# A change to a kernel

A Trainium2 kernel in raw Bass. Each change is traced through the code before it is run; then its result is given, and at the end why.

## The kernel

This version passes the check below. Lines that stand in the diff are not repeated here, as marked.

~~~python
import concourse.bass as bass
from concourse import mybir
from contextlib import ExitStack
def cond_resid_kernel(nc: bass.Bass, a, out):
    f32, f32r = mybir.dt.float32, mybir.dt.float32r
    ALU, ACT, AX = mybir.AluOpType, mybir.ActivationFunctionType, mybir.AxisListType
    B, C, L = a["x"].shape
    GROUP = a["W0"].shape[0]
    TAPS = a["W0"].shape[1] // C
# ... lines 10 to 53 stand in the diff
        m_pair = sb("m_pair", [C, 2, C], f32r)
        m_saved = nc.dram_tensor("m_saved", [ODD, C, 2, C], f32).ap()
# ... lines 56 to 72 stand in the diff
        total = [sb(f"total{l}", [B, 1]) for l in range(2)]
# ... lines 74 to 94 stand in the diff
        small_loaded = sem("small_operands_loaded")
# ... lines 96 to 108 stand in the diff
        h2_ready = sem("hidden2_in_sbuf")
        score_done = sem("scores_in_psum")
        top_ready = sem("score_maximum_negated")
        exp_ready = sem("exponentials_ready")
        share_ready = sem("one_over_their_sum")
        att_ready = sem("attention_ready")
        diag_ready = sem("attention_on_diagonal")
        att_t_done = sem("attention_transposed_in_psum")
        att_t_ready = sem("attention_transposed_in_sbuf")
        mix_done = sem("mix_half_in_psum")
        mix_copied = sem("mix_half_in_sbuf")
        bias_l_done = sem("layer_bias_in_psum")
# ... lines 121 to 144 stand in the diff
        m_done = sem("middle_matrix_in_psum")
        m_ready = sem("middle_matrix_in_sbuf")
# ... lines 147 to 166 stand in the diff
        def halves(tile, half):
            return tile[:, half * PH // 2:(half + 1) * PH // 2, :]
        block = ctx.enter_context(nc.Block())
# ... lines 170 to 182 stand in the diff
            def spread_m(b, slot):
                sp.wait_ge(m_stored, DMA * (b + 1))
                for q in range(PH):
# ... lines 186 to 303 stand in the diff
                act.dma_start(expert[l][:, :, :], a[f"e{l}"].rearrange("k r c -> r k c")
                              ).then_inc(experts_loaded, DMA)
            act.wait_ge(small_loaded, DMA)
            for l in range(2):
# ... lines 308 to 314 stand in the diff
                                     ).then_inc(h2_ready, 1)
            for l in range(2):
                act.wait_ge(top_ready, l + 1)
                nc.scalar.activation(att[l][:, :], early[2 + l][0:B, 0:K], ACT.Exp, bias=top[l][:, :],
                                     accum_out=total[l][:, :]).then_inc(exp_ready, 1)
            for l in range(2):
                for n in range(2):
                    act.wait_ge(mix_done, 2 * l + n + 1)
                    nc.scalar.copy(mix[l][:, :, :].rearrange("p b k -> p (b k)")[:, n * N:(n + 1) * N],
                                   early[2 + n]).then_inc(mix_copied, 1)
            act.wait_ge(bias_l_done, 2)
# ... lines 326 to 385 stand in the diff
                        if k == 0:
                            wait(dve, m_done, b)
                        else:
                            dve.wait_ge(mix_ready[l], K * b + k)
                        nc.vector.scalar_tensor_tensor(mixed[l][:, :], expert[l][:, k, :],
                                                       mix[l][:, b, k:k + 1],
                                                       ident[:, :] if k == 0 else mixed[l][:, :],
# ... lines 393 to 453 stand in the diff
                for h in range(2):
                    ks = slice(h * K // 2, (h + 1) * K // 2)
                    nc.vector.tensor_tensor(vec_part[:, :, ks], mix[l][:, :, ks],
# ... lines 457 to 463 stand in the diff
                nc.vector.tensor_tensor(to[:, :], to[:, :], bias_l[:, l, :], ALU.add
                                        ).then_inc(vec_summed, 1)
# ... lines 466 to 549 stand in the diff
                for g in range(G):
                    for part, x in ((0, x1_hi), (0, x1_lo), (1, x1_hi)):
                        for q in range(PH):
                            mm = nc.tensor.matmul(tile[:, q, :], m_rows[rows_of(q), slot, g, part, :],
# ... lines 554 to 567 stand in the diff
                nc.tensor.matmul(early[l][:, 0:B], w0[l][:, :], cond_t[:, :], start=True, stop=True
                                 ).then_inc(h1_done, 1)
            for l in range(2):
                nc.tensor.matmul(early[2 + l][:, 0:B], cw[l][:, :], cond_t[:, :], start=True, stop=True
                                 ).then_inc(ctx_done, 1)
            for l in range(2):
                pe.wait_ge(h1_ready, l + 1)
                nc.tensor.matmul(early[l][:, 0:B], w1[l][:, :], h1[l][:, :], start=True, stop=True
                                 ).then_inc(h2_done, 1)
            pe.wait_ge(ident_ready, 1)
            pe.wait_ge(rows_loaded, 2 * DMA)
            pe.wait_ge(ctx_ready, 2)
            for l in range(2):
                pe.wait_ge(h2_ready, l + 1)
# ... lines 582 to 593 stand in the diff
                                    ).then_inc(att_t_done, 1)
            pe.wait_ge(exp_ready, 2)
            for l in range(2):
                pe.wait_ge(diag_ready, l + 1)
# ... lines 598 to 606 stand in the diff
                                 start=True, stop=True).then_inc(bias_l_done, 1)
            def expert_vectors(l):
                w, vector = ((expert_t, bias1), (expert[1], carried))[l]
                for k in range(K):
                    mm = nc.tensor.matmul(vec_ps[:, k // (K // 2), k % (K // 2) * B:][:, 0:B],
                                          w[:, k, :], vector[:, :], start=True, stop=True)
                mm.then_inc(vec_done, 1)
            pe.wait_ge(bias4_all, 1)
            pe.wait_ge(bias_l_ready, 1)
            pe.wait_ge(expert_t_loaded, DMA)
            expert_vectors(0)
            pe.wait_ge(mix_copied, 4)
            middle_matrix(0, banks[1])
            middle(0, 0, banks[0])
# ... lines 621 to 646 stand in the diff
    from concourse.bass_utils import run_bass_kernel_spmd
    def grouped(w):
        out_c, in_c, k = w.shape
        return w.reshape(out_c // in_c, in_c, in_c, k).transpose(2, 3, 0, 1).reshape(in_c, -1)
    v = {n: np.asarray(x) for n, x in inputs.items()}
    laid = {
        "x": v["x"],
        "W0": grouped(v["L0_cond_weight"]), "W1": grouped(v["L3_cond_weight"]),
        "e0": v["L1_cond_weight"][..., 0], "e1": v["L2_cond_weight"][..., 0].transpose(0, 2, 1),
        "e0_t": v["L1_cond_weight"][..., 0].transpose(0, 2, 1),
    }
    middle = [f"L{l + 1}_cond_" for l in range(2)]
    laid["small"] = np.concatenate(
        [v["cond_128"].T, v["fside_S_0"][:, None], *(v[n + "W0"] for n in middle),
         *(v[n + "W1"] for n in middle), v["L0_cond_c_weight"].T, v["L3_cond_c_weight"].T,
         *(v[n + "W2"] for n in middle), *(v[n + "b0"][:, None] for n in middle),
         *(v[n + "b1"][:, None] for n in middle)], axis=1)
    laid["b2"] = np.stack([v[n + "b2"] for n in middle])[None]
    laid["bias_k"] = np.stack([v[n + "bias_k"] for n in middle], axis=1)
    nc = bacc.Bacc("TRN2", target_bir_lowering=False, num_devices=1)
    arrays, args = {}, {}
    for name, x in laid.items():
        x = np.ascontiguousarray(x)
        arrays[f"in_{name}"] = x
        args[name] = nc.dram_tensor(f"in_{name}", x.shape, mybir.dt.from_np(x.dtype),
                                    kind="ExternalInput").ap()
    out = nc.dram_tensor("out", v["x"].shape, mybir.dt.from_np(v["x"].dtype),
                         kind="ExternalOutput").ap()
    cond_resid_kernel(nc, args, out)
    return run_bass_kernel_spmd(nc, [arrays], core_ids=[0]).results[0]["out"]
~~~

## The check

Each version is built for the chip and then run in the instruction-level simulator with its race detector on. The run must end, and the outputs must be finite and agree with the reference within bounds. A version can fail by a data race, a semaphore race, a deadlock, NaN or inf, wrong values, a read of memory that it has not written, or a refusal by the build. The simulator fills memory that was never written with NaN and refuses most reads of bytes that still belong to an earlier tile.

## Change 1, to the kernel above

~~~diff
--- before.py
+++ after.py
@@ -10,44 +10,26 @@
     G = C // GROUP
     PH = C // GROUP
     N = L // PH
-    BLK = (PH + TAPS - 1) // PH
-    HALO = BLK // 2
-    STRIPS = PH * BLK
+    EDGE = TAPS // 2
     K = a["e0"].shape[0]
     DMA = 16
     ODD = 2
-    out_rows = out.rearrange("b (g c) l -> b c g l", g=G)
-    def of_group(g):
-        return slice(g, G * (GROUP - 1) + g + 1, G)
     def rows_of(n):
         return slice(GROUP * n, GROUP * (n + 1))
-    def by_channel(columns):
-        return columns.rearrange("p (g c) -> p c g", g=G)
     ctx = ExitStack()
     with ctx:
         def sb(name, shape, dt=f32):
             return ctx.enter_context(nc.sbuf_tensor(name, shape, dt))
         def sem(name):
             return ctx.enter_context(nc.semaphore(name))
-        x_in = sb("x_in", [C, ODD, L])
-        x_hi = sb("x_hi", [C, PH // 2, N + 2 * HALO, 2], f32r)
-        x_lo = sb("x_lo", [C, PH // 2, N + 2 * HALO, 2], f32r)
+        x_in = sb("x_in", [C, ODD, L + 2 * EDGE])
         x1_hi = sb("x1_hi", [C, G, N], f32r)
         x1_lo = sb("x1_lo", [C, G, N], f32r)
-        x3_ch = sb("x3_ch", [C, PH, N])
-        x3_ph = sb("x3_ph", [C, G, N])
-        x3_hi = sb("x3_hi", [C, G, N + 2 * HALO], f32r)
-        x3_lo = sb("x3_lo", [C, G, N + 2 * HALO], f32r)
-        x4_ph = sb("x4_ph", [C, G, N])
-        x4_ch = sb("x4_ch", [C, PH, N])
-        x_out = sb("x_out", [C, ODD, L])
-        taps0 = sb("taps0", [C, TAPS, GROUP])
-        w0_hi = sb("w0_hi", [C, STRIPS, PH, GROUP], f32r)
-        w0_lo = sb("w0_lo", [C, STRIPS, PH, GROUP], f32r)
-        band = x_out[:, 1, 0:STRIPS * C].rearrange("r (j g o) -> r j g o", j=STRIPS, g=G)
-        w1_hi = sb("w1_hi", [C, BLK, G, C], f32r)
-        w1_lo = sb("w1_lo", [C, BLK, G, C], f32r)
+        x3 = sb("x3", [C, L + 2 * EDGE])
+        x4 = sb("x4", [C, ODD, G, N])
+        taps = [sb(f"taps{l}", [C, TAPS, G, GROUP]) for l in range(2)]
         expert = [sb(f"expert{l}", [C, K, C]) for l in range(2)]
+        expert_t = sb("expert_t", [C, K, C])
         mix = [sb(f"mix{l}", [C, B, K]) for l in range(2)]
         mixed = [sb(f"mixed{l}", [C, C]) for l in range(2)]
         m_t = sb("m_t", [C, C])
@@ -56,17 +38,18 @@
         m_rows = sb("m_rows", [C, ODD, G, 2, C], f32r)
         bias1 = sb("bias1", [C, B])
         bias_l = sb("bias_l", [C, 2, B])
-        bias4 = sb("bias4", [C, B])
         bias4_ch = sb("bias4_ch", [C, B])
+        bias4_g = sb("bias4_g", [C, G, B])
+        bias4 = sb("bias4", [C, G, B])
         bias3 = sb("bias3", [C, B])
-        bias3_ch = sb("bias3_ch", [C, B])
         carried = sb("carried", [C, B])
-        bias3_now = sb("bias3_now", [C, 1])
-        bias4_now = sb("bias4_now", [C, 1])
+        bias3_now = sb("bias3_now", [C, ODD])
+        bias4_now = sb("bias4_now", [C, ODD, G])
         ident = sb("ident", [C, C])
         ones = sb("ones", [C, C])
-        turn = sb("turn", [C, C])
         in_rank = sb("in_rank", [C, GROUP])
+        in_group = sb("in_group", [C, G])
+        spread = sb("spread", [C, PH, GROUP])
         b2 = sb("b2", [1, 2, K])
         bias_k = sb("bias_k", [K, 2, C])
         top = [sb(f"top{l}", [B, 1]) for l in range(2)]
@@ -74,21 +57,16 @@
         share = [sb(f"share{l}", [B, 1]) for l in range(2)]
         att = [sb(f"att{l}", [B, K]) for l in range(2)]
         att_t = sb("att_t", [K, 2, B])
-        att_diag = [t[0:B, :, :].rearrange("p g n -> p (g n)")[:, 0:B * K] for t in (x4_ph, x4_ch)]
-        expert_t = x3_ph[:, :, :].rearrange("p g n -> p (g n)")[:, 0:K * C].rearrange(
-            "p (k c) -> p k c", k=K)
-        vec_part = x3_ch[:, :, :].rearrange("p q n -> p (q n)")[:, 0:B * K].rearrange(
-            "p (b k) -> p b k", k=K)
-        spare = x3_ph[:, G // 2:, :].rearrange("p g n -> p (g n)")
-        small = spare[:, 0:a["small"].shape[1]]
+        att_diag = [sb(f"att_diag{l}", [B, B, K]) for l in range(2)]
+        vec_part = sb("vec_part", [C, B, K])
+        small = sb("small", list(a["small"].shape))
         columns = iter(range(small.shape[1]))
         def take(width):
             first = [next(columns) for _ in range(width)][0]
             return small[:, first:first + width]
         cond_t, side = take(B), take(1)
         w0, w1, cw, w2, b0, b1 = ([take(width) for l in range(2)] for width in (C, C, C, K, 1, 1))
-        spare = x3_ch[:, PH // 2:, :].rearrange("p q n -> p (q n)")
-        h1, h2 = ([spare[:, (2 * n + l) * B:(2 * n + l + 1) * B] for l in range(2)] for n in range(2))
+        h1, h2 = ([sb(f"h{n}_{l}", [C, B]) for l in range(2)] for n in (1, 2))
         banks = [ctx.enter_context(nc.psum_tensor(f"banks{n}", [C, PH, N], f32)) for n in range(2)]
         early = [banks[1][:, n, :] for n in range(PH)]
         vec_ps = banks[1][:, 0:2, 0:K // 2 * B]
@@ -96,13 +74,11 @@
         rows_loaded = sem("b2_and_bias_k_loaded")
         experts_loaded = sem("experts_loaded")
         expert_t_loaded = sem("transposed_experts_loaded")
-        taps0_loaded = sem("conv1_taps_loaded")
-        taps1_placed = sem("conv4_taps_placed")
-        zeroed = sem("ident_ones_halos_filled")
-        strips_zeroed = sem("conv1_weights_zeroed")
+        taps_loaded = [sem(f"taps{l}_loaded") for l in range(2)]
+        zeroed = sem("ident_ones_edges_filled")
         ident_ready = sem("identity_ready")
-        rank_ready = sem("row_in_group_mask_ready")
-        turn_ready = sem("channel_order_matrix_ready")
+        masks_ready = sem("rank_group_and_spread_masks_ready")
+        taps_ready = sem("taps_with_residual")
         h1_done = sem("hidden1_in_psum")
         h1_ready = sem("hidden1_in_sbuf")
         h2_done = sem("hidden2_in_psum")
@@ -121,24 +97,14 @@
         bias_l_ready = sem("layer_bias_in_sbuf")
         ctx_done = sem("context_in_psum")
         ctx_ready = sem("context_bias_in_sbuf")
-        bias4_done = sem("bias4_by_row_in_psum")
-        bias4_all = sem("bias4_by_row_in_sbuf")
+        bias4_g_ready = sem("bias4_by_group_ready")
+        bias4_done = sem("bias4_by_segment_row_in_psum")
+        bias4_all = sem("bias4_by_segment_row_in_sbuf")
         vec_done = sem("expert_vectors_in_psum")
         vec_weighted = sem("expert_vectors_weighted")
         vec_summed = sem("expert_vectors_summed")
-        bias3_done = sem("x3_bias_by_row_in_psum")
-        bias3_all = sem("x3_bias_by_row_in_sbuf")
-        taps0_ready = sem("conv1_taps_with_residual")
-        w0_hi_ready = sem("conv1_weights_high")
-        w0_lo_ready = sem("conv1_weights_low")
-        band_zeroed = sem("band_zeroed")
-        band_ready = sem("band_with_residual")
-        w1_hi_ready = sem("conv4_weights_high")
-        w1_lo_ready = sem("conv4_weights_low")
         x_loaded = [sem(f"x_loaded{n}") for n in range(ODD)]
-        x_hi_ready = sem("x_high_ready")
-        x_lo_ready = sem("x_low_ready")
-        conv1_done = sem("conv1_group_done")
+        conv1_done = sem("conv1_done")
         x1_high = sem("x1_half_high_ready")
         x1_split = sem("x1_half_split")
         mix_ready = [sem(f"mixed_matrix{l}_term_added") for l in range(2)]
@@ -147,20 +113,15 @@
         m_high = sem("middle_matrix_high_ready")
         m_split = sem("middle_matrix_split")
         m_stored = sem("middle_matrix_in_dram")
-        m_spread = sem("middle_matrix_spread_to_phase_rows")
+        m_spread = sem("middle_matrix_spread_to_segment_rows")
         bias3_ready = sem("x3_bias_ready")
-        mid_done = sem("middle_phase_done")
+        mid_done = sem("middle_done")
         x3_ready = sem("x3_half_evacuated")
-        x3_moved = [sem(f"x3_group{g}_moved_to_phase_rows") for g in range(G)]
-        x3_high = sem("x3_group_high_ready")
-        x3_split = sem("x3_group_split")
-        bias4_ready = sem("bias4_ready")
-        conv4_done = sem("conv4_group_done")
+        bias4_ready = sem("x4_bias_ready")
+        conv4_done = sem("conv4_done")
         x4_ready = sem("x4_half_evacuated")
-        x4_moved = sem("x4_moved_to_channel_rows")
-        x_joined = sem("x_out_half_joined")
         x_stored = [sem(f"x_stored{n}") for n in range(ODD)]
-        ALL_ZEROED = 2 + 4 * 2
+        ALL_ZEROED = 2 + 2 * ODD + 2
         def wait(eng, s, value):
             if not (isinstance(value, int) and value <= 0):
                 eng.wait_ge(s, value)
@@ -170,13 +131,8 @@
         @block.sync
         def _(sp):
             def load(b, slot):
-                wait(sp, x_lo_ready, b - 1)
-                sp.dma_start(x_in[:, slot, :], a["x"][b, :, :]).then_inc(x_loaded[slot], DMA)
-            def move_x3(b):
-                sp.wait_ge(x3_ready, 2 * b + 2)
-                for g in range(G):
-                    sp.dma_start(x3_ph[:, g, :], x3_ch[of_group(g), :, :]
-                                 ).then_inc(x3_moved[g], DMA)
+                wait(sp, conv1_done, b - 1)
+                sp.dma_start(x_in[:, slot, EDGE:L + EDGE], a["x"][b, :, :]).then_inc(x_loaded[slot], DMA)
             def save_m(b, slot):
                 sp.wait_ge(m_split, b + 1)
                 sp.dma_start(m_saved[slot, :, :, :], m_pair[:, :, :].bitcast(f32)).then_inc(m_stored, DMA)
@@ -186,118 +142,82 @@
                     sp.dma_start(m_rows[rows_of(q), slot, :, :, :].bitcast(f32),
                                  m_saved[slot, :, :, :].rearrange("(g c) t o -> c g t o", g=G)
                                  ).then_inc(m_spread, DMA)
-            def move_x4(b, half):
-                sp.wait_ge(x4_ready, 2 * b + half + 1)
-                for g in range(half * G // 2, (half + 1) * G // 2):
-                    sp.dma_start(x4_ch[of_group(g), :, :], x4_ph[:, g, :]
-                                 ).then_inc(x4_moved, DMA)
             def store(b, slot):
-                sp.wait_ge(x_joined, 2 * b + 2)
-                sp.dma_start(out_rows[b, :, :, :], x_out[:, slot, :]).then_inc(x_stored[slot], DMA)
-            def step(b, slot, first=False, load_next=True, last=False):
-                if not (first and slot == 0):
-                    move_x3(b - 1)
-                if load_next:
-                    load(b + 2, slot)
-                if not first:
+                sp.wait_ge(x4_ready, 2 * b + 2)
+                rows = out[b, :, :].rearrange("(g o) (p n) -> p o g n", g=G, p=PH)
+                for p in range(PH):
+                    sp.dma_start(rows[p], x4[rows_of(p), slot, :, :]).then_inc(x_stored[slot], DMA)
+            def step(b, slot, early=B, load_next=True, last=False):
+                if early >= 2:
                     store(b - 2, slot)
                 if not last:
                     save_m(b + 1, 1 - slot)
-                if not (first and slot == 0):
-                    move_x4(b - 1, 0)
+                if load_next:
+                    load(b + 2, slot)
                 if not last:
                     spread_m(b + 1, 1 - slot)
-                if not (first and slot == 0):
-                    move_x4(b - 1, 1)
             load(0, 0)
-            taps = a["W0"].rearrange("c (k g o) -> c k g o", k=TAPS, g=G)
-            for g in range(G):
-                sp.dma_start(taps0[rows_of(g), :, :], taps[:, :, g, :]).then_inc(taps0_loaded, DMA)
-            sp.dma_start(expert_t, a["e0_t"].rearrange("k r c -> r k c")).then_inc(expert_t_loaded, DMA)
-            load(1, 1)
-            sp.wait_ge(band_zeroed, 1)
-            taps = a["W1"].rearrange("c (k g o) -> c k g o", k=TAPS, g=G)
-            for p in range(PH):
-                rows, first = slice(p, PH * (GROUP - 1) + p + 1, PH), PH - 1 - p
-                sp.dma_start(band[rows, first:first + TAPS, :, :], taps).then_inc(taps1_placed, DMA)
+            for l in range(2):
+                for g in range(G):
+                    sp.dma_start(taps[l][rows_of(g), :, :, :],
+                                 a[f"W{l}"].rearrange("c (k g o) -> c k g o", k=TAPS, g=G)
+                                 ).then_inc(taps_loaded[l], DMA)
+                if l == 0:
+                    sp.dma_start(expert_t[:, :, :], a["e0_t"].rearrange("k r c -> r k c")
+                                 ).then_inc(expert_t_loaded, DMA)
+                    load(1, 1)
             save_m(0, 0)
             spread_m(0, 0)
             for b in range(ODD):
-                step(b, b, first=True)
+                step(b, b, early=b)
             with sp.Fori(1, B // ODD - 1) as i:
                 for odd in range(ODD):
                     step(ODD * i + odd, odd)
             for b in range(B - ODD, B):
                 step(b, b % ODD, load_next=False, last=(b == B - 1))
-            move_x3(B - 1)
-            store(B - 2, 0)
-            for half in range(2):
-                move_x4(B - 1, half)
-            store(B - 1, 1)
+            for b in range(B - ODD, B):
+                store(b, b % ODD)
             for slot in range(ODD):
-                sp.wait_ge(x_stored[slot], DMA * B // ODD)
+                sp.wait_ge(x_stored[slot], DMA * PH * B // ODD)
         @block.gpsimd
         def _(pool):
             pool.memset(ident[:, :], 0.0).then_inc(zeroed, 1)
             pool.memset(ones[:, :], 1.0).then_inc(zeroed, 1)
-            for h in (x_hi, x_lo):
-                for edge in (h[:, :, 0:HALO, :], h[:, :, N + HALO:N + 2 * HALO, :]):
-                    pool.memset(edge.bitcast(f32), 0.0).then_inc(zeroed, 1)
-            for h in (x3_hi, x3_lo):
-                for edge in (h[:, :, 0:HALO], h[:, :, N + HALO:N + 2 * HALO]):
-                    pool.memset(edge.bitcast(f32), 0.0).then_inc(zeroed, 1)
+            for row in (x_in[:, 0, :], x_in[:, 1, :], x3[:, :]):
+                for edge in (row[:, 0:EDGE], row[:, L + EDGE:L + 2 * EDGE]):
+                    pool.memset(edge, 0.0).then_inc(zeroed, 1)
             pool.wait_ge(zeroed, ALL_ZEROED)
             pool.affine_select(out=ident[:, :], in_=ident[:, :], compare_op=ALU.not_equal, fill=1.0,
                                base=0, pattern=[[-1, C]], channel_multiplier=1
                                ).then_inc(ident_ready, 1)
-            for w in (w0_hi, w0_lo):
-                pool.memset(w[:, :, :, :].bitcast(f32), 0.0).then_inc(strips_zeroed, 1)
-            pool.memset(band[:, :, :, :], 0.0).then_inc(band_zeroed, 1)
         @block.scalar
         def _(act):
-            def high_x(b, slot, turn):
-                act.wait_ge(x_loaded[slot], DMA * (turn + 1))
-                wait(act, conv1_done, G * b)
-                nc.scalar.copy(x_hi[:, :, HALO:N + HALO, :],
-                               x_in[:, slot, :].rearrange("c (n h i) -> c h n i", h=PH // 2, i=2)
-                               ).then_inc(x_hi_ready, 1)
-            def high_x1(b, tile, half):
-                if half == 0:
-                    wait(act, mid_done, PH * b)
-                act.wait_ge(conv1_done, G * b + (half + 1) * G // 2)
-                nc.scalar.copy(halves(x1_hi, half), halves(tile, half)).then_inc(x1_high, 1)
-            def join(b, slot, turn, half):
-                if half == 0:
-                    act.wait_ge(x4_moved, DMA * G * (b + 1))
-                    wait(act, x_stored[slot], DMA * turn)
-                    act.wait_ge(bias4_ready, b + 1)
-                nc.scalar.activation(halves(x_out[:, slot, :].rearrange("c (n p) -> c p n", p=PH), half),
-                                     halves(x4_ch, half), ACT.Identity, bias=bias4_now[:, :]
-                                     ).then_inc(x_joined, 1)
-            def evacuate_x4(b, tile, half):
-                if half == 0:
-                    wait(act, x4_moved, DMA * G * b)
-                act.wait_ge(conv4_done, G * b + (half + 1) * G // 2)
-                nc.scalar.copy(halves(x4_ph, half), halves(tile, half)).then_inc(x4_ready, 1)
-            def evacuate_x3(b, tile):
+            def high_x1(b, tile):
+                act.wait_ge(conv1_done, b + 1)
+                for half in range(2):
+                    nc.scalar.copy(halves(x1_hi, half), halves(tile, half)).then_inc(x1_high, 1)
+            def evacuate_x4(b, slot, turn, tile):
+                wait(act, x_stored[slot], DMA * PH * turn)
+                act.wait_ge(bias4_ready, b + 1)
+                act.wait_ge(conv4_done, b + 1)
+                for g in range(G // 2):
+                    done = nc.scalar.activation(x4[:, slot, g, :], tile[:, g, :], ACT.Identity,
+                                                bias=bias4_now[:, slot, g:g + 1])
+                done.then_inc(x4_ready, 1)
+            def evacuate_x3(b, slot, tile):
                 act.wait_ge(bias3_ready, b + 1)
-                act.wait_ge(mid_done, PH * (b + 1))
+                act.wait_ge(mid_done, b + 1)
                 for half in range(2):
-                    nc.scalar.activation(halves(x3_ch, half), halves(tile, half), ACT.Identity,
-                                         bias=bias3_now[:, :]).then_inc(x3_ready, 1)
-            def step(b, slot, turn, first=False, last=False):
-                if not first:
-                    for half in range(2):
-                        join(b - 2, slot, turn - 1, half)
-                for half in range(2):
-                    high_x1(b, banks[slot], half)
-                if not last:
-                    high_x(b + 1, 1 - slot, turn + slot)
-                if not (first and slot == 0):
-                    for half in range(2):
-                        evacuate_x4(b - 1, banks[1 - slot], half)
-                evacuate_x3(b, banks[slot])
-            act.dma_start(small, a["small"]).then_inc(small_loaded, DMA)
+                    columns = x3[:, EDGE:L + EDGE].rearrange("c (p n) -> c p n", p=PH)
+                    nc.scalar.activation(halves(columns, half), halves(tile, half), ACT.Identity,
+                                         bias=bias3_now[:, slot:slot + 1]).then_inc(x3_ready, 1)
+            def step(b, slot, turn, early=B):
+                if early >= 1:
+                    evacuate_x3(b - 1, 1 - slot, banks[1 - slot])
+                high_x1(b, banks[slot])
+                if early >= 1:
+                    evacuate_x4(b - 1, 1 - slot, turn - 1 + slot, banks[1 - slot])
+            act.dma_start(small[:, :], a["small"]).then_inc(small_loaded, DMA)
             act.dma_start(b2[:, :, :], a["b2"]).then_inc(rows_loaded, DMA)
             act.dma_start(bias_k[:, :, :], a["bias_k"]).then_inc(rows_loaded, DMA)
             for l in range(2):
@@ -308,7 +228,6 @@
                 act.wait_ge(h1_done, l + 1)
                 nc.scalar.activation(h1[l][:, :], early[l][:, 0:B], ACT.Gelu, bias=b0[l][:, :]
                                      ).then_inc(h1_ready, 1)
-            high_x(0, 0, 0)
             for l in range(2):
                 act.wait_ge(h2_done, l + 1)
                 nc.scalar.activation(h2[l][:, :], early[l][:, 0:B], ACT.Gelu, bias=b1[l][:, :]
@@ -326,60 +245,71 @@
             nc.scalar.copy(bias_l[:, :, :].rearrange("p l b -> p (l b)"), early[1][:, 2 * B:4 * B]
                            ).then_inc(bias_l_ready, 1)
             act.wait_ge(bias4_done, 1)
-            nc.scalar.copy(bias4_ch[:, :], early[0][:, 0:B]).then_inc(bias4_all, 1)
+            nc.scalar.copy(bias4[:, :, :].rearrange("p g b -> p (g b)"), early[0]).then_inc(bias4_all, 1)
             for b in range(2 * ODD):
-                step(b, b % ODD, b // ODD, first=(b < ODD))
-            with act.Fori(2, B // ODD - 1) as i:
+                step(b, b % ODD, b // ODD, early=b)
+            with act.Fori(2, B // ODD) as i:
                 for odd in range(ODD):
                     step(ODD * i + odd, odd, i)
-            for b in range(B - ODD, B):
-                step(b, b % ODD, b // ODD, last=(b == B - 1))
-            for half in range(2):
-                join(B - 2, 0, B // ODD - 1, half)
-            for half in range(2):
-                evacuate_x4(B - 1, banks[0], half)
-            for half in range(2):
-                join(B - 1, 1, B // ODD - 1, half)
+            evacuate_x3(B - 1, 1, banks[1])
+            evacuate_x4(B - 1, 1, B // ODD - 1, banks[1])
         @block.vector
         def _(dve):
             dve.wait_ge(ident_ready, 1)
             nc.vector.tensor_reduce(in_rank[:, :], ident[:, :].rearrange("p (g c) -> p c g", g=G),
-                                    AX.X, ALU.add).then_inc(rank_ready, 1)
-            nc.vector.tensor_copy(turn[:, :].rearrange("p (c g) -> p c g", g=G), by_channel(ident[:, :])
-                                  ).then_inc(turn_ready, 1)
+                                    AX.X, ALU.add).then_inc(masks_ready, 1)
+            nc.vector.tensor_reduce(in_group[:, :], ident[:, :].rearrange("p (g c) -> p g c", g=G),
+                                    AX.X, ALU.add).then_inc(masks_ready, 1)
+            dve.wait_ge(masks_ready, 2)
+            nc.vector.tensor_copy(spread[:, :, :], in_rank[:, :].unsqueeze(1).broadcast_to([C, PH, GROUP])
+                                  ).then_inc(masks_ready, 1)
+            def add_residual(l):
+                dve.wait_ge(taps_loaded[l], DMA * G)
+                centre = taps[l][:, EDGE, :, :]
+                nc.vector.tensor_tensor(centre, centre,
+                                        in_rank[:, :].unsqueeze(1).broadcast_to([C, G, GROUP]), ALU.add
+                                        ).then_inc(taps_ready, 1)
+            add_residual(0)
             dve.wait_ge(small_loaded, DMA)
-            for l, to in enumerate((bias1, bias4)):
+            for l, to in enumerate((bias1, bias4_ch)):
                 dve.wait_ge(ctx_done, l + 1)
                 nc.vector.tensor_scalar(to[:, :], early[2 + l][:, 0:B], side[:, :], None, ALU.add
                                         ).then_inc(ctx_ready, 1)
-            dve.wait_ge(taps0_loaded, DMA * G)
-            dve.wait_ge(rank_ready, 1)
-            nc.vector.tensor_tensor(taps0[:, TAPS // 2, :], taps0[:, TAPS // 2, :], in_rank[:, :], ALU.add
-                                    ).then_inc(taps0_ready, 1)
-            dve.wait_ge(taps0_ready, 1)
-            dve.wait_ge(strips_zeroed, 2)
-            for p in range(PH):
-                nc.vector.tensor_copy(w0_hi[:, p:p + TAPS, p, :], taps0[:, :, :]).then_inc(w0_hi_ready, 1)
+            dve.wait_ge(ctx_ready, 2)
+            nc.vector.tensor_tensor(bias4_g[:, :, :], bias4_ch[:, :].unsqueeze(1).broadcast_to([C, G, B]),
+                                    in_group[:, :].unsqueeze(2).broadcast_to([C, G, B]), ALU.mult
+                                    ).then_inc(bias4_g_ready, 1)
             for l in range(2):
                 dve.wait_ge(score_done, l + 1)
                 nc.vector.tensor_reduce(top[l][:, :], early[2 + l][0:B, 0:K], AX.X, ALU.max, negate=True
                                         ).then_inc(top_ready, 1)
-            for p in range(PH):
-                dve.wait_ge(w0_hi_ready, p + 1)
-                nc.vector.tensor_tensor(w0_lo[:, p:p + TAPS, p, :], taps0[:, :, :],
-                                        w0_hi[:, p:p + TAPS, p, :].bitcast(f32), ALU.subtract
-                                        ).then_inc(w0_lo_ready, 1)
-            def low_x(b, slot):
-                dve.wait_ge(x_hi_ready, b + 1)
-                nc.vector.tensor_tensor(x_lo[:, :, HALO:N + HALO, :],
-                                        x_in[:, slot, :].rearrange("c (n h i) -> c h n i", h=PH // 2, i=2),
-                                        x_hi[:, :, HALO:N + HALO, :].bitcast(f32), ALU.subtract
-                                        ).then_inc(x_lo_ready, 1)
-            def low_x1(b, tile, half):
-                dve.wait_ge(x1_high, 2 * b + half + 1)
-                nc.vector.tensor_tensor(halves(x1_lo, half), halves(tile, half),
-                                        halves(x1_hi, half).bitcast(f32), ALU.subtract
-                                        ).then_inc(x1_split, 1)
+            for l in range(2):
+                dve.wait_ge(exp_ready, l + 1)
+                nc.vector.reciprocal(share[l][:, :], total[l][:, :]).then_inc(share_ready, 1)
+                dve.wait_ge(share_ready, l + 1)
+                nc.vector.tensor_scalar(att[l][:, :], att[l][:, :], share[l][:, :], None, ALU.mult
+                                        ).then_inc(att_ready, 1)
+                dve.wait_ge(att_ready, l + 1)
+                nc.vector.tensor_tensor(att_diag[l][:, :, :],
+                                        att[l][:, :].unsqueeze(1).broadcast_to([B, B, K]),
+                                        ident[0:B, 0:B].unsqueeze(2).broadcast_to([B, B, K]), ALU.mult
+                                        ).then_inc(diag_ready, 1)
+            dve.wait_ge(att_t_done, 2)
+            nc.vector.tensor_copy(att_t[:, :, :].rearrange("k l b -> k (l b)"), early[1][0:K, 0:2 * B]
+                                  ).then_inc(att_t_ready, 1)
+            def low_x1(b, tile):
+                for half in range(2):
+                    dve.wait_ge(x1_high, 2 * b + half + 1)
+                    nc.vector.tensor_tensor(halves(x1_lo, half), halves(tile, half),
+                                            halves(x1_hi, half).bitcast(f32), ALU.subtract
+                                            ).then_inc(x1_split, 1)
+            def evacuate_x4(b, slot, turn, tile):
+                wait(dve, x_stored[slot], DMA * PH * turn)
+                dve.wait_ge(bias4_ready, b + 1)
+                dve.wait_ge(conv4_done, b + 1)
+                nc.vector.tensor_tensor(halves(x4[:, slot, :, :], 1), halves(tile, 1),
+                                        bias4_now[:, slot, G // 2:].unsqueeze(2).broadcast_to(
+                                            [C, G // 2, N]), ALU.add).then_inc(x4_ready, 1)
             def mix_experts(b):
                 for k in range(K):
                     for l in range(2):
@@ -393,61 +323,29 @@
                                                        ALU.mult, ALU.add).then_inc(mix_ready[l], 1)
             def split_m(b, tile):
                 dve.wait_ge(m_done, b + 1)
-                nc.vector.tensor_copy(m_t[:, :].rearrange("p (c g) -> p c g", g=G),
-                                      by_channel(tile[:, PH - 1, 0:C])).then_inc(m_ready, 1)
+                nc.vector.tensor_copy(m_t[:, :], tile[:, PH - 1, 0:C]).then_inc(m_ready, 1)
                 wait(dve, m_stored, DMA * b)
                 dve.wait_ge(m_ready, b + 1)
                 nc.vector.tensor_copy(m_pair[:, 0, :], m_t[:, :]).then_inc(m_high, 1)
                 dve.wait_ge(m_high, b + 1)
                 nc.vector.tensor_tensor(m_pair[:, 1, :], m_t[:, :], m_pair[:, 0, :].bitcast(f32),
                                         ALU.subtract).then_inc(m_split, 1)
-            def split_x3(b):
-                for g in range(G + 1):
-                    if g < G:
-                        dve.wait_ge(x3_moved[g], DMA * (b + 1))
-                        nc.vector.tensor_copy(x3_hi[:, g, HALO:N + HALO], x3_ph[:, g, :]
-                                              ).then_inc(x3_high, 1)
-                    if g >= 1:
-                        dve.wait_ge(x3_high, G * b + g)
-                        nc.vector.tensor_tensor(x3_lo[:, g - 1, HALO:N + HALO], x3_ph[:, g - 1, :],
-                                                x3_hi[:, g - 1, HALO:N + HALO].bitcast(f32),
-                                                ALU.subtract).then_inc(x3_split, 1)
-            def set_bias3(b):
-                wait(dve, x3_ready, 2 * b)
-                nc.vector.tensor_scalar(bias3_now[:, :], bias3_ch[:, bass.ds(b, 1)], 0.0, None, ALU.add
-                                        ).then_inc(bias3_ready, 1)
-            def set_bias4(b):
-                wait(dve, x_joined, 2 * b)
-                nc.vector.tensor_scalar(bias4_now[:, :], bias4_ch[:, bass.ds(b, 1)], 0.0, None, ALU.add
-                                        ).then_inc(bias4_ready, 1)
-            def step(b, slot, first=False, load_next=True, last=False):
-                if not (first and slot == 0):
-                    split_x3(b - 1)
-                set_bias3(b)
-                if not first:
-                    set_bias4(b - 2)
-                for half in range(2):
-                    low_x1(b, banks[slot], half)
+            def set_biases(b, slot):
+                wait(dve, x3_ready, 2 * (b - 1))
+                nc.vector.tensor_scalar(bias3_now[:, slot:slot + 1], bias3[:, bass.ds(b, 1)], 0.0, None,
+                                        ALU.add).then_inc(bias3_ready, 1)
+                wait(dve, x4_ready, 2 * (b - 1))
+                nc.vector.tensor_scalar(bias4_now[:, slot, :], bias4[:, :, b], 0.0, None,
+                                        ALU.add).then_inc(bias4_ready, 1)
+            def step(b, slot, turn, early=B, mix_next=True, last=False):
+                set_biases(b, slot)
                 if not last:
                     split_m(b + 1, banks[1 - slot])
-                    low_x(b + 1, 1 - slot)
-                if load_next:
+                if mix_next:
                     mix_experts(b + 2)
-            low_x(0, 0)
-            for l in range(2):
-                dve.wait_ge(exp_ready, l + 1)
-                nc.vector.reciprocal(share[l][:, :], total[l][:, :]).then_inc(share_ready, 1)
-                dve.wait_ge(share_ready, l + 1)
-                nc.vector.tensor_scalar(att[l][:, :], att[l][:, :], share[l][:, :], None, ALU.mult
-                                        ).then_inc(att_ready, 1)
-                dve.wait_ge(att_ready, l + 1)
-                nc.vector.tensor_tensor(att_diag[l].rearrange("p (b k) -> p b k", k=K),
-                                        att[l][:, :].unsqueeze(1).broadcast_to([B, B, K]),
-                                        ident[0:B, 0:B].unsqueeze(2).broadcast_to([B, B, K]), ALU.mult
-                                        ).then_inc(diag_ready, 1)
-            dve.wait_ge(att_t_done, 2)
-            nc.vector.tensor_copy(att_t[:, :, :].rearrange("k l b -> k (l b)"), early[1][0:K, 0:2 * B]
-                                  ).then_inc(att_t_ready, 1)
+                low_x1(b, banks[slot])
+                if early >= 1:
+                    evacuate_x4(b - 1, 1 - slot, turn - 1 + slot, banks[1 - slot])
             def carry_bias(l):
                 of, to = ((bias1, carried), (carried, bias3))[l]
                 dve.wait_ge(vec_done, l + 1)
@@ -457,7 +355,7 @@
                                             vec_ps[:, h, :].rearrange("p (k b) -> p b k", b=B),
                                             ALU.mult).then_inc(vec_weighted, 1)
                 dve.wait_ge(vec_weighted, 2 * l + 2)
-                nc.vector.tensor_reduce(to[:, :], vec_part, AX.X, ALU.add).then_inc(vec_summed, 1)
+                nc.vector.tensor_reduce(to[:, :], vec_part[:, :, :], AX.X, ALU.add).then_inc(vec_summed, 1)
                 dve.wait_ge(vec_summed, 3 * l + 1)
                 nc.vector.tensor_tensor(to[:, :], to[:, :], of[:, :], ALU.add).then_inc(vec_summed, 1)
                 dve.wait_ge(vec_summed, 3 * l + 2)
@@ -466,84 +364,41 @@
             dve.wait_ge(experts_loaded, 2 * DMA)
             dve.wait_ge(mix_copied, 4)
             mix_experts(0)
-            for half in range(2):
-                low_x1(0, banks[0], half)
+            low_x1(0, banks[0])
             split_m(0, banks[1])
             dve.wait_ge(bias_l_ready, 1)
             carry_bias(0)
             mix_experts(1)
             carry_bias(1)
-            dve.wait_ge(bias3_done, 1)
-            nc.vector.tensor_copy(bias3_ch[:, :], early[2][:, 0:B]).then_inc(bias3_all, 1)
-            dve.wait_ge(bias3_all, 1)
-            set_bias3(0)
+            dve.wait_ge(vec_summed, 6)
+            dve.wait_ge(bias4_all, 1)
+            set_biases(0, 0)
             split_m(1, banks[1])
-            low_x(1, 1)
             mix_experts(2)
-            dve.wait_ge(taps1_placed, DMA * PH)
-            for q in range(PH):
-                column = band[:, PH * HALO + PH - 1 - q, :, :]
-                same = ident[:, :].rearrange("r (o q) -> r q o", q=PH)[:, q, :]
-                nc.vector.tensor_tensor(column, column, same.unsqueeze(1).broadcast_to([C, G, GROUP]),
-                                        ALU.add).then_inc(band_ready, 1)
-            def columns_of(q):
-                return (band[:, PH - 1 - q:PH * (BLK - 1) + PH - q:PH, :, :],
-                        *(w[:, :, :, :].rearrange("r m g (o q) -> r q m g o", q=PH)[:, q]
-                          for w in (w1_hi, w1_lo)))
-            dve.wait_ge(band_ready, PH)
-            for q in range(PH):
-                whole, high, _ = columns_of(q)
-                nc.vector.tensor_copy(high, whole).then_inc(w1_hi_ready, 1)
-            for q in range(PH):
-                whole, high, low = columns_of(q)
-                dve.wait_ge(w1_hi_ready, q + 1)
-                nc.vector.tensor_tensor(low, whole, high.bitcast(f32), ALU.subtract
-                                        ).then_inc(w1_lo_ready, 1)
-            dve.wait_ge(bias4_all, 1)
+            add_residual(1)
             for b in range(1, 2 * ODD):
-                step(b, b % ODD, first=(b < ODD))
+                step(b, b % ODD, b // ODD, early=b)
             with dve.Fori(2, B // ODD - 1) as i:
                 for odd in range(ODD):
-                    step(ODD * i + odd, odd)
+                    step(ODD * i + odd, odd, i)
             for b in range(B - ODD, B):
-                step(b, b % ODD, load_next=False, last=(b == B - 1))
-            split_x3(B - 1)
-            set_bias4(B - 2)
-            set_bias4(B - 1)
+                step(b, b % ODD, b // ODD, mix_next=False, last=(b == B - 1))
+            evacuate_x4(B - 1, 1, B // ODD - 1, banks[1])
         @block.tensor
         def _(pe):
-            def conv1_strips(b, tile, strips):
-                for d in strips:
-                    shift, q = d // PH, d % PH
-                    for w, x in ((w0_hi, x_hi), (w0_hi, x_lo), (w0_lo, x_hi)):
+            def conv_taps(l, row, tile, which):
+                for t in which:
+                    for p in range(PH):
                         for g in range(G):
-                            mm = nc.tensor.matmul(
-                                tile[:, g, :], w[rows_of(g), d, :, :].rearrange("c q o -> c (q o)"),
-                                x[rows_of(g), q // 2, shift:shift + N, q % 2],
-                                start=(d == 0 and x is x_hi and w is w0_hi),
-                                stop=(d == STRIPS - 1 and w is w0_lo))
-                            if d == STRIPS - 1 and w is w0_lo:
-                                mm.then_inc(conv1_done, 1)
-            def conv1(b, tile):
-                pe.wait_ge(x_lo_ready, b + 1)
-                wait(pe, x4_ready, 2 * (b - 1))
-                conv1_strips(b, tile, range(STRIPS))
+                            mm = nc.tensor.matmul(tile[rows_of(p), g, :], taps[l][rows_of(g), t, g, :],
+                                                  row[rows_of(g), N * p + t:N * p + t + N],
+                                                  start=(t == 0), stop=(t == TAPS - 1))
+                return mm
             def middle_matrix(b, tile):
                 pe.wait_ge(mix_ready[0], K * (b + 1))
                 pe.wait_ge(mix_ready[1], K * (b + 1))
                 nc.tensor.matmul(tile[:, PH - 1, 0:C], mixed[0][:, :], mixed[1][:, :], start=True,
                                  stop=True).then_inc(m_done, 1)
-            def conv4(b, tile, m_aside):
-                for g in range(G):
-                    pe.wait_ge(x3_split, G * b + g + 1)
-                    if g == G - 1 and m_aside:
-                        pe.wait_ge(m_ready, b + 3)
-                    for m in range(BLK):
-                        for w, x in ((w1_hi, x3_hi), (w1_hi, x3_lo), (w1_lo, x3_hi)):
-                            mm = nc.tensor.matmul(tile[:, g, :], w[:, m, g, :], x[:, g, m:m + N],
-                                                  start=(m == 0 and x is x3_hi and w is w1_hi),
-                                                  stop=(m == BLK - 1 and w is w1_lo))
-                    mm.then_inc(conv4_done, 1)
             def middle(b, slot, tile):
                 pe.wait_ge(m_spread, DMA * G * (b + 1))
                 pe.wait_ge(x1_split, 2 * b + 2)
@@ -554,14 +409,25 @@
                                                   x[rows_of(q), g, :],
                                                   start=(g == 0 and part == 0 and x is x1_hi),
                                                   stop=(g == G - 1 and part == 1))
-                            if g == G - 1 and part == 1:
-                                mm.then_inc(mid_done, 1)
-            def step(b, slot, last=False):
-                conv1(b, banks[slot])
+                mm.then_inc(mid_done, 1)
+            FIRST = range(0, 4)
+            REST = range(4, TAPS)
+            def step(b, slot, turn, last=False):
+                loaded, evacuated = DMA * (turn + 1), 2 * (b - 1)
+                if not isinstance(b, int):
+                    loaded, evacuated = pe.snap(loaded), pe.snap(evacuated)
+                pe.wait_ge(taps_ready, 1)
+                pe.wait_ge(x_loaded[slot], loaded)
+                wait(pe, x4_ready, evacuated)
+                conv_taps(0, x_in[:, slot, :], banks[slot], FIRST)
+                pe.wait_ge(x3_ready, 2 * b)
                 if not last:
-                    pe.wait_ge(x3_ready, 2 * b)
                     middle_matrix(b + 1, banks[1 - slot])
-                conv4(b - 1, banks[1 - slot], not last)
+                conv_taps(0, x_in[:, slot, :], banks[slot], REST).then_inc(conv1_done, 1)
+                pe.wait_ge(taps_ready, 2)
+                if not last:
+                    pe.wait_ge(m_ready, b + 2)
+                conv_taps(1, x3, banks[1 - slot], range(TAPS)).then_inc(conv4_done, 1)
                 middle(b, slot, banks[slot])
             pe.wait_ge(small_loaded, DMA)
             for l in range(2):
@@ -582,12 +448,14 @@
                 nc.tensor.matmul(early[2 + l][0:B, 0:K], h2[l][:, :], w2[l][:, :], start=True, stop=False)
                 nc.tensor.matmul(early[2 + l][0:B, 0:K], ones[0:1, 0:B], b2[:, l, :], start=False,
                                  stop=True).then_inc(score_done, 1)
-            pe.wait_ge(turn_ready, 1)
-            nc.tensor.matmul(early[0][:, 0:B], turn[:, :], bias4[:, :], start=True, stop=True
+            pe.wait_ge(bias4_g_ready, 1)
+            pe.wait_ge(masks_ready, 3)
+            nc.tensor.matmul(early[0], spread[:, :, :].rearrange("c p o -> c (p o)"),
+                             bias4_g[:, :, :].rearrange("c g b -> c (g b)"), start=True, stop=True
                              ).then_inc(bias4_done, 1)
-            pe.wait_ge(w0_lo_ready, PH)
-            pe.wait_ge(x_lo_ready, 1)
-            conv1_strips(0, banks[0], range(0, STRIPS // 2))
+            pe.wait_ge(taps_ready, 1)
+            pe.wait_ge(x_loaded[0], DMA)
+            conv_taps(0, x_in[:, 0, :], banks[0], FIRST)
             pe.wait_ge(att_ready, 2)
             for l in range(2):
                 nc.tensor.transpose(early[1][0:K, l * B:(l + 1) * B], att[l][:, :], ident[0:B, 0:B]
@@ -598,9 +466,10 @@
                 for n in range(2):
                     if l == 1:
                         pe.wait_ge(mix_copied, n + 1)
-                    nc.tensor.matmul(early[2 + n], ones[0:B, :], att_diag[l][:, n * N:(n + 1) * N],
+                    nc.tensor.matmul(early[2 + n], ones[0:B, :],
+                                     att_diag[l][:, :, :].rearrange("p b k -> p (b k)")[:, n * N:(n + 1) * N],
                                      start=True, stop=True).then_inc(mix_done, 1)
-            conv1_strips(0, banks[0], range(STRIPS // 2, STRIPS))
+            conv_taps(0, x_in[:, 0, :], banks[0], REST).then_inc(conv1_done, 1)
             pe.wait_ge(att_t_ready, 1)
             for l in range(2):
                 nc.tensor.matmul(early[1][:, (2 + l) * B:(3 + l) * B], bias_k[:, l, :], att_t[:, l, :],
@@ -621,26 +490,20 @@
             pe.wait_ge(vec_summed, 3)
             pe.wait_ge(experts_loaded, 2 * DMA)
             expert_vectors(1)
-            pe.wait_ge(vec_summed, 6)
-            nc.tensor.matmul(early[2][:, 0:B], turn[:, :], bias3[:, :], start=True, stop=True
-                             ).then_inc(bias3_done, 1)
             pe.wait_ge(m_ready, 1)
             middle_matrix(1, banks[1])
-            pe.wait_ge(x_lo_ready, 2)
-            pe.wait_ge(bias3_all, 1)
+            pe.wait_ge(vec_summed, 6)
             pe.wait_ge(m_ready, 2)
-            conv1_strips(1, banks[1], range(STRIPS))
-            pe.wait_ge(x3_ready, 2)
-            middle_matrix(2, banks[0])
-            pe.wait_ge(w1_lo_ready, PH)
-            conv4(0, banks[0], True)
-            middle(1, 1, banks[1])
+            for b in range(1, ODD):
+                step(b, b % ODD, b // ODD)
             with pe.Fori(1, B // ODD - 1) as i:
                 for odd in range(ODD):
-                    step(ODD * i + odd, odd)
+                    step(ODD * i + odd, odd, i)
             for b in range(B - ODD, B):
-                step(b, b % ODD, last=(b == B - 1))
-            conv4(B - 1, banks[0], False)
+                step(b, b % ODD, b // ODD, last=(b == B - 1))
+            pe.wait_ge(taps_ready, 2)
+            pe.wait_ge(x3_ready, 2 * B)
+            conv_taps(1, x3, banks[1], range(TAPS)).then_inc(conv4_done, 1)
 def kernel(**inputs):
     import numpy as np
     import concourse.bacc as bacc
~~~

### Trace

1. The hunks in order:
- Buffers: the hi/lo tiles of x and x3, the band, `turn` and the overlaid scratch views go. `x_in` and one `x3` gain `EDGE` columns; `x4`, `taps`, `att_diag`, `vec_part`, `small`, `h1`/`h2`, the masks and `bias4_g` get tiles.
- Semaphores: `taps_loaded[l]`, `masks_ready`, `taps_ready`, `bias4_g_ready` are new. `conv1_done`, `conv4_done`, `mid_done` now rise once per sample. `ALL_ZEROED` changes.
- Sync: x3/x4 moves go; `store` makes `PH` DMAs from `x4`.
- Pool: six edge memsets.
- Scalar: `evacuate_x3` into `x3`, half of `evacuate_x4`.
- Vector: masks, residual taps, `bias4_g`, `set_biases`, the other half of `evacuate_x4`.
- Tensor: `conv_taps` in fp32, new `step`, new tail.

2. Are the layouts consistent? `conv_taps` writes `tile[rows_of(p), g, :]` from columns `N*p+t` to `N*p+t+N`: tap 0 of segment 0 starts at column 0, and the last tap of the last segment ends at L+2*EDGE. `middle` reads rows `rows_of(q)` and writes all channels into `tile[:, q, :]`, which `evacuate_x3` places at "(p n)". `m_t` is now in plain channel order, which fits. The store's "(g o) (p n) -> p o g n" matches `x4`. These agree.

3. Bias and residual. `in_rank[c,o]` spread over p, multiplied with `bias4_ch[c,b]*in_group[c,g]`, gives `bias4[32p+o,g,b]` equal to channel 32g+o, for groups of 32. The copy from all of `early[0]` needs N = G*B; the shape values are not printed, but K=8, G=4 fits the existing N = K*B/2. The centre tap adds `in_rank` for every g, and only the matching g is used. The values come out right.

4. Are the edges written before use? Pool does 2+6=8 memsets, and `ALL_ZEROED` = 2+4+2 = 8. PE waits `ident_ready` before its first conv, so they are.

5. PSUM flags and banks. `start=(t == 0)` clears one bank by one 32-row quadrant, according to the Trainium skill's PSUM page. Each (p, g) owns a separate quadrant of bank g when N is 512. Row tile g alone writes bank g in the conv, so different row tiles do not meet. ACT takes banks 0,1 of `x4` and DVE takes 2,3. In the x1 split, `x1_high` keeps DVE behind ACT by one half. No collision is visible.

6. Start-up. PE runs bias4, `FIRST`, transposes and `REST` (`conv1_done`=1). ACT `high_x1(0)` and DVE `low_x1(0)` give `x1_split`=2, and SP's spread gives `m_spread`=64, so `middle(0)` runs. `bias4_all` is awaited before the expert vectors overwrite `early[0]`. `vec_summed` 6 and `m_ready` 2 precede `step(1)`, which clears `banks[1]`. There `x3_ready` ≥ 2 follows ACT's `evacuate_x3(0)`; `m_ready` ≥ 3 comes from DVE `split_m(2)`, which does not need conv4. `add_residual(1)` is before DVE's steps, so `taps_ready` reaches 2. No cycle appears.

7. Middle trip, b=6. SP `load(8)` waits `conv1_done` ≥ 7, so conv1(6) has finished with slot 0. PE waits `x_loaded[0]` ≥ 16*4 (turn 3) and `x4_ready` ≥ 10, samples 0..4, which frees `banks[0]`. `evacuate_x3(6)` waits `mid_done` ≥ 7; middle(6) follows conv4(5) on PE, and MATMULs complete in program order per the Trainium skill's TensorE page, so overwriting `x3` is safe. `evacuate_x4(5, 1, 2)` waits `x_stored[1]` ≥ 128, the two earlier stores of four DMAs. `bias4_now` and `bias3_now` are protected by `2*(b-1)`. The reuse is ordered.

8. Does `x4_ready` still identify a sample? It now has two incrementing engines: ACT's `done.then_inc(x4_ready, 1)` and DVE's `.then_inc(x4_ready, 1)`. For `store(b)`, the wait is `2 * b + 2`. Could ACT(b) and ACT(b+1) satisfy it without DVE(b)? ACT(b+1) needs conv4(b+1), issued in PE `step(b+2)` after `x4_ready` ≥ 2(b+1). By induction only samples 0..b can contribute to that wait, so both halves of b are done. The middle trips hold.

9. The last trips. PE's last `step` is B-1, whose wait is 2(B-2), covering samples up to B-3. The tail then waits only `taps_ready` 2 and `x3_ready` 2B before conv4(B-1). SP's `store(B-2)` waits for 2B-2. Starting from 2B-4, the remaining increments are ACT(B-2), DVE(B-2), ACT(B-1), DVE(B-1). What holds ACT(B-1) behind DVE(B-2)?
- `bias4_ready` ≥ B comes from `set_biases(B-1)`, which precedes `evacuate_x4(B-2)` on DVE.
- `conv4_done` ≥ B follows `x3_ready` 2B, then `mid_done` B, then `x1_split` 2B, from `low_x1(B-1)`, also before DVE's `evacuate_x4(B-2)`.
- `x_stored[1]` concerns older stores of the other slot.

None orders them. ACT(B-2) plus ACT(B-1) can make 2B-2 while DVE's half of sample B-2 is unwritten, and the store would read `x4` slot 0, groups 2 and 3. DVE is likely earlier in actual time, but no semaphore says so.

10. Tile growth, briefly. The removed hi/lo, x3 and w0/w1 tiles outweigh the additions. `bias4[:, :, b]` indexes dynamically as `mix[l][:, b, k:k+1]` does. `FIRST`/`REST` assumes TAPS above 4, whose value is not printed.

11. Forecast: values, start-up and steady-state reuse look sound. The one open place is SP's `store(B-2)` wait on `x4_ready`, which increments from two engines can meet in different combinations because the tail lacks the wait that `step` has. That is a semaphore race independent of likely timing, and the data race behind it is its consequence.

Verdict before the run: it fails with a semaphore race (chance of passing: 27 in 100).

### Result

The version failed with a semaphore race.

~~~text
SemaphoreRace: Activation (I-350) increments semaphore 152:x4_half_evacuated from 255 to 256 and is not ordered after SP (I-205)'s wait for it >= 254, which can be met by DVE (I-985) (incremented it to 253) and also by this update: on hardware the wait may pass after either.
~~~

## Trying a fix

Step 9 found it: with B at 128, SP's wait >= 254 is `store(B-2)`, DVE's 253 is one of the counted updates, and Activation's 255 to 256 is its half of sample B-1. The tensor tail must wait for both halves of B-2 before the last conv4.

~~~diff
--- before.py
+++ after.py
@@ -504,4 +504,5 @@
             pe.wait_ge(taps_ready, 2)
             pe.wait_ge(x3_ready, 2 * B)
+            pe.wait_ge(x4_ready, 2 * (B - 1))
             conv_taps(1, x3, banks[1], range(TAPS)).then_inc(conv4_done, 1)
 def kernel(**inputs):
~~~

Both increments of sample B-1 need `conv4_done` at B, so they now follow the 254 increments that SP counts. The evacuations of sample B-2 need only the conv4 issued in the last `step`, so the added wait closes no cycle. It gives the tail the guard that `step` has. The remaining risk is a second race in another semaphore or buffer that this message hid; the trace and a recount of the reuse show none. Chance of passing: 86 in 100.

The patched version passed the check.

The run confirms that the tail wait closes the race; the patched version was not run on a chip. The patch cures the fault and gives up only the overlap of the last conv4 with DVE's half of sample B-2's evacuation; ACT's half already came before `evacuate_x3(B - 1, 1, banks[1])` in its queue, which the tail awaited. The forecast's "need only the conv4 issued in the last `step`" is false: `evacuate_x4` also waits for `x_stored[slot]` and `bias4_ready`. Neither depends on the tail, so no cycle follows.

## Why change 1 failed

A wait for at least a count is safe from an uncounted increment that is ordered after the wait or after the increments it counted. This is a rule of the race check. Before change 1, ACT alone incremented `x4_ready`, and its queue order fixed which updates made each count.

On a chip the program permits the store to read groups 2 and 3 of `x4` slot 0 before DVE writes them. Whether DVE could lag through the rest of PE's work, final conv4 included, was not run.

The trace in hindsight. The verdict and its cause were right. Step 9 decided it, by counting the epilogue's waits and testing three candidate orderings, none of which closes the gap. Step 8's induction holds for the loop: the patched version adds only the tail wait to the `x4_ready` ordering. Steps 3 and 10 rested on sizes not printed; the pass shows in the simulator that the values, the `bias4` indexing, the tap split and the space are acceptable.

To carry over. When a semaphore gains a second incrementing engine, recount each wait in the epilogue too: a wait inside the loop step that keeps the next sample's increments away may be missing from the peeled last stage.
